# A change to a kernel

A Trainium2 kernel in Tile for eight cores. Each change is traced through the code before it is run; then its result is given, and at the end why.

## The inputs

From the reference program:

~~~python
kernel_name = 'mk_sandwich_d1_jaxref_r8_28a12d'
~~~

The reference program's inputs, by name, type and shape, before any split over the cores:

~~~text
L0_attn_x: bfloat16 [8, 512, 128]
L0_attn_ln_g: bfloat16 [128]
L0_attn_ln_b: bfloat16 [128]
L0_attn_W_in: bfloat16 [128, 512]
L0_attn_conv_w: bfloat16 [256, 1, 4]
L0_attn_conv_b: bfloat16 [256]
L0_attn_W_xp: bfloat16 [256, 40]
L0_attn_W_dt: bfloat16 [8, 256]
L0_attn_dt_bias: bfloat16 [256]
L0_attn_A_log: bfloat16 [256, 16]
L0_attn_D_skip: bfloat16 [256]
L0_attn_W_out: bfloat16 [256, 128]
L0_ffn_W_router: bfloat16 [128, 8]
L0_ffn_b_router: bfloat16 [8]
L0_ffn_W1: bfloat16 [8, 128, 512]
L0_ffn_b1: bfloat16 [8, 512]
L0_ffn_W2: bfloat16 [8, 512, 128]
L0_ffn_b2: bfloat16 [8, 128]
~~~

## The kernel

This version passes the check below. Lines that stand in the diff are not repeated here, as marked.

~~~python
import concourse.bass as bass
from concourse import mybir
dt = mybir.dt
F32, F32R, BF, FH = dt.float32, dt.float32r, dt.bfloat16, dt.float16
ACT = mybir.ActivationFunctionType
OP = mybir.AluOpType
ET = mybir.EngineType
BIG = 1e20
EPS = 1e-5
NCH = 4
T = 128
LNEXP = "natural_log_exp_and_others"
def input_shard_spec():
    return {"L0_attn_x": (("core_a", "core_b", "hbm"), None, None)}
def kernel(tc, ins, outs):
    nc = tc.nc
    out = outs[0]
    x = ins["L0_attn_x"]
    V, S, G, PE = nc.vector, nc.scalar, nc.gpsimd, nc.tensor
    with (
        tc.sbuf_pool(name="w", bufs=1) as wp,
# ... lines 22 to 27 stand in the diff
    ):
# ... lines 29 to 57 stand in the diff
        wrl = wp.tile([128, 8], BF, name="wrl")
        brt = wp.tile([1, 8], BF, name="brt")
        w2 = wp.tile([128, 32, 128], BF, name="w2")
        b2 = wp.tile([1, 1024], BF, name="b2")
        def load_ffn():
            nc.sync.dma_start(out=w1[:], in_=ins["L0_ffn_W1"].rearrange("e i f -> i e f"))
            nc.sync.dma_start(
                out=w1l[:],
                in_=ins["L0_ffn_W1"][:, 127:128, :].rearrange("e i f -> i e f").broadcast_to([128, 8, 512]),
            )
            nc.sync.dma_start(out=wr[:], in_=ins["L0_ffn_W_router"][:, :])
            nc.sync.dma_start(out=wrl[:], in_=ins["L0_ffn_W_router"][127:128, :].broadcast_to([128, 8]))
# ... lines 70 to 81 stand in the diff
        V.memset(xnT[:, 0:3].bitcast(F32), 0.0)
        wxr = wp.tile([128, 2, 128], F32R, name="wxr")
        V.memset(wxr[:].bitcast(F32), 0.0)
        epsc = wp.tile([128, 2], F32, name="epsc")
        V.memset(epsc[:, 0:1], EPS)
        V.memset(epsc[:, 1:2], EPS * EPS)
        onesr = wp.tile([1, 128], F32R, name="onesr")
# ... lines 89 to 103 stand in the diff
            S.activation(l[:], var_ap, ACT.Ln, bias=epsc[:, b:b + 1], scale=scale)
# ... lines 105 to 211 stand in the diff
                PE.transpose(ps[:, h, :], du[:, h, tsl(c)], ident[:])
# ... lines 213 to 256 stand in the diff
                nc.sync.dma_start(out=w1[127:128, :, :], in_=ins["L0_ffn_b1"].rearrange("(o e) f -> o e f", o=1))
        def wr_prep():
            V.tensor_tensor(wrf[:], wr[:], wrl[:], op=OP.subtract)
# ... lines 260 to 266 stand in the diff
            c, j = divmod(s, 8)
            return c, j // 4, j % 4
        def mm_a(s):
            c, h, g = sg(s)
            ps = bank("a", bufs=2)
            for j in range(4):
# ... lines 273 to 279 stand in the diff
            c, h, g = sg(s)
            ps = bank("b", bufs=2)
            PE.matmul(ps[:], lhsT=duT[c][:, h, :], rhs=dBt[c][:, g * 4:g * 4 + 4, :].rearrange("p n t -> p (n t)"), start=True, stop=(c == 0))
# ... lines 283 to 304 stand in the diff
            if h == 0 and g == 0:
                PY[c] = bank("y", [128, 2, T])
            for j in range(4):
                PE.matmul(PY[c][:, h, :], lhsT=id16[:], rhs=Q[s][:, j, :], start=(g == 0 and j == 0), stop=False)
            if g == 3:
                PE.matmul(PY[c][:, h, :], lhsT=dD[:, h, :], rhs=xc[:, h, tsl(c)], start=False, stop=True)
        P = [dict() for _ in range(NCH)]
        def stats(src):
            s6 = cp.tile([128, 6], F32, name="s6")
            V.bn_stats(s6[:], src)
            s2 = cp.tile([128, 2], F32, name="s2")
            V.bn_aggr(s2[:], s6[:])
            r = cp.tile([128, 1], F32, name="r")
            rstd(r[:], s2[:, 1:2], 1)
            return s2, r
        def p_yz(c):
            yz = cp.tile([128, 2, T], F32R, name="yz")
            V.tensor_tensor(yz[:], PY[c][:], sz[:, :, tsl(c)], op=OP.mult)
            P[c]["yz"] = yz
        def p_out(c):
            ps = bank("m", [128, 128])
            for h in range(2):
                PE.matmul(ps[:], lhsT=P[c]["yz"][:, h, :], rhs=wo[:, h, :], start=(h == 0), stop=False)
            PE.matmul(ps[:], lhsT=identb[:], rhs=xn0[:, c, :], start=False, stop=True)
            P[c]["o"] = ps
        def p_ln3(c):
            P[c]["s3"] = stats(P[c]["o"][:])
        def p_x1(c):
# ... lines 333 to 341 stand in the diff
            V.memset(xf[:, 127:128], 1.0)
            V.tensor_scalar(xf[:, 0:127], P[c]["x1"][:, 0:127], s2[:, 0:1], r[:], op0=OP.subtract, op1=OP.mult)
            P[c]["xf"] = xf
        def p_xt(c):
            ps = bank("m", [128, 128])
            PE.transpose(ps[:], P[c]["xf"][:], ident[:])
            xfb = cp.tile([128, 128], BF, name="xfb")
            S.activation(xfb[:], ps[:], ACT.Copy)
            xfT = cp.tile([128, 128], F32, name="xfT")
            V.tensor_copy(xfT[:], ps[:])
            P[c]["xfb"], P[c]["xfT"] = xfb, xfT
        def p_lg(c):
            ps = bank("m", [128, 8])
            PE.matmul(ps[:], lhsT=P[c]["xfT"][:], rhs=wrf[:], start=True, stop=True)
            P[c]["lgp"] = ps
        def p_r1(c):
            lg = cp.tile([128, 8], F32, name="lg")
            V.tensor_copy(lg[:], P[c]["lgp"][:])
            m8 = cp.tile([128, 8], F32, name="m8")
            V.max(m8[:], lg[:])
            nm = cp.tile([128, 1], F32, name="nm")
            V.tensor_scalar(nm[:], m8[:, 0:1], -1.0, None, op0=OP.mult)
            el = cp.tile([128, 8], F32, name="el")
            S.activation(el[:], lg[:], ACT.Exp, bias=nm[:])
            P[c]["r"] = (lg, m8, el)
        def p_r2(c):
            lg, m8, el = P[c]["r"]
            em = cp.tile([128, 8], F32, name="em")
            sm = cp.tile([128, 1], F32, name="sm")
            V.scalar_tensor_tensor(em[:], lg[:], m8[:, 1:2], el[:], op0=OP.is_ge, op1=OP.mult, accum_out=sm[:])
            ri = cp.tile([128, 1], F32, name="ri")
            V.reciprocal(ri[:], sm[:])
            wt = cp.tile([128, 8], F32, name="wt")
            V.tensor_scalar(wt[:], em[:], ri[:], None, op0=OP.mult)
            dW = cp.tile([128, 8, 128], BF, name="dW")
            P[c]["wt"], P[c]["dW"] = wt, dW
        def p_dw(c, g):
            sel(P[c]["dW"][:, g * 4:g * 4 + 4], P[c]["wt"][:, g * 4:g * 4 + 4].unsqueeze(2).broadcast_to([128, 4, 128]), 4)
        def p_l1(c, e, tag="h", eng="S"):
            ps = bank(tag, [128, 4, 128], bufs=2 if tag in "ab" else 1)
            for f in range(4):
                PE.matmul(ps[:, f, :], lhsT=w1[:, e, f * 128:(f + 1) * 128], rhs=P[c]["xfb"][:], start=True, stop=True)
            hr = sp.tile([128, 4, 128], BF, name="hr")
            if eng == "S":
                S.activation(hr[:], ps[:], ACT.Relu)
            else:
                V.tensor_scalar(hr[:], ps[:], 0.0, None, op0=OP.max)
            P[c]["hr", e] = hr
        def p_l2(c, e):
            eh, e4 = divmod(e, 4)
            if e4 == 0:
                ps = bank("e", [128, 4, 128])
                P[c]["E", eh] = ps
                PE.matmul(ps[:].rearrange("p e d -> p (e d)"), lhsT=onesb[:], rhs=b2[:, eh * 512:(eh + 1) * 512], start=True, stop=False)
            ps = P[c]["E", eh]
            for f in range(4):
                PE.matmul(ps[:, e4, :], lhsT=P[c]["hr", e][:, f, :], rhs=w2[:, e * 4 + f, :], start=False, stop=(f == 3 and e4 == 3))
        def p_ye(c, eh):
            if eh == 0:
                P[c]["ye"] = cp.tile([128, 8, 128], BF, name="ye")
            S.activation(P[c]["ye"][:, eh * 4:eh * 4 + 4, :], P[c]["E", eh][:], ACT.Copy)
        def p_cmb(c):
            ps = bank("m", [128, 128])
# ... lines 405 to 464 stand in the diff
                    at(sl + 9 + e, p_l2, c, e)
                    if e % 4 == 3:
                        at(sl + 9 + e, p_ye, c, e // 4)
                at(sl + 7, p_r1, c)
                at(sl + 8, p_r2, c)
# ... lines 470 to 480 stand in the diff
            if s + 2 < NS:
# ... lines 482 to 492 stand in the diff
        mine = outb[:].rearrange("p c d -> p (c d)")
        with tc.collective(replica_groups=[list(range(8))], shared_outs=[every[:]], sems=1) as cc:
            (recv,) = cc.sems
            cc.remote_dma_broadcast_einops(every[:], mine, remote_sem=recv, repeat="R p f -> S p R f")
            cc.wait_inc(recv, 16, acquire=[every[:]])
        nc.sync.dma_start(
            out=out.rearrange("b (c p) d -> p b c d", p=128),
            in_=every[:].rearrange("p b (c d) -> p b c d", d=128),
        )
~~~

## The check

Each version is built for the chip and then run in the instruction-level simulator with its race detector on. The run must end, and the outputs must be finite and agree with the reference within bounds. A version can fail by a data race, a semaphore race, a deadlock, NaN or inf, wrong values, a read of memory that it has not written, or a refusal by the build. The simulator fills memory that was never written with NaN and refuses most reads of bytes that still belong to an earlier tile. Tile gives a tile its slot at its first write; tiles of one tag take their slots in the order in which the code first writes them, while other ready work may be reordered; a deadlock over slots is found when the kernel is built.

## Change 1, to the kernel above

~~~diff
--- before.py
+++ after.py
@@ -22,6 +22,7 @@
         tc.sbuf_pool(name="f", bufs=1) as fp,
         tc.sbuf_pool(name="ch", bufs=2) as cp,
         tc.sbuf_pool(name="sc", bufs=3) as sp,
+        tc.sbuf_pool(name="ac", bufs=5) as ap_,
         tc.psum_pool(name="ps", bufs=1) as pp,
         tc.tile_pool(name="dr", bufs=1, space=bass.MemoryType.DRAM) as dp,
         tc.manual_schedule(engines={ET.PE, ET.Activation, ET.DVE, ET.Pool}),
@@ -29,29 +30,41 @@
         def bank(tag, shape=(128, 512), dtype=F32, bufs=1):
             return pp.tile(list(shape), dtype, name="ps_" + tag, tag=tag, bufs=bufs)
         x_sb = fp.tile([128, NCH, 128], BF, name="x_sb")
-        nc.sync.dma_start(out=x_sb[:], in_=x[0].rearrange("(c p) d -> p c d", p=128))
+        xv = x[0].rearrange("(c p) d -> p c d", p=128)
+        nc.sync.dma_start(out=x_sb[:, 0, :], in_=xv[:, 0, :])
         win = wp.tile([128, 512], BF, name="win")
-        nc.scalar.dma_start(out=win[:], in_=ins["L0_attn_W_in"][:, :])
+        nc.sync.dma_start(out=win[:], in_=ins["L0_attn_W_in"][:, :])
         cwr = wp.tile([128, 1024], BF, name="cwr")
         nc.sync.dma_start(
             out=cwr[:],
             in_=ins["L0_attn_conv_w"].rearrange("d o k -> o (d k)").broadcast_to([128, 1024]),
         )
-        rows = wp.tile([6, 128], BF, name="rows")
-        nc.scalar.dma_start(out=rows[4:6, :], in_=ins["L0_attn_D_skip"].rearrange("(h p) -> h p", p=128))
-        nc.sync.dma_start(out=rows[2:3, :], in_=ins["L0_attn_ln_g"].rearrange("(h p) -> h p", p=128))
-        nc.sync.dma_start(out=rows[3:4, :], in_=ins["L0_attn_ln_b"].rearrange("(h p) -> h p", p=128))
-        nc.sync.dma_start(out=rows[0:2, :], in_=ins["L0_attn_conv_b"].rearrange("(h p) -> h p", p=128))
+        alog = wp.tile([128, 2, 16], BF, name="alog")
+        nc.sync.dma_start(out=alog[:], in_=ins["L0_attn_A_log"].rearrange("(h p) n -> p h n", p=128))
         wxp = wp.tile([128, 2, 40], BF, name="wxp")
         nc.sync.dma_start(out=wxp[:], in_=ins["L0_attn_W_xp"].rearrange("(h p) n -> p h n", p=128))
         wdt = wp.tile([8, 256], BF, name="wdt")
         nc.sync.dma_start(out=wdt[:], in_=ins["L0_attn_W_dt"][:, :])
-        dtrow = wp.tile([1, 256], BF, name="dtrow")
-        nc.sync.dma_start(out=dtrow[:], in_=ins["L0_attn_dt_bias"].rearrange("(o d) -> o d", o=1))
-        alog = wp.tile([128, 2, 16], BF, name="alog")
-        nc.sync.dma_start(out=alog[:], in_=ins["L0_attn_A_log"].rearrange("(h p) n -> p h n", p=128))
-        wout = wp.tile([128, 2, 128], BF, name="wout")
-        nc.scalar.dma_start(out=wout[:], in_=ins["L0_attn_W_out"].rearrange("(h p) n -> p h n", p=128))
+        nc.sync.dma_start(out=x_sb[:, 1:NCH, :], in_=xv[:, 1:NCH, :])
+        onesf = wp.tile([128, 128], F32, name="onesf")
+        G.memset(onesf[:], 1.0)
+        ident = wp.tile([128, 128], F32, name="ident")
+        def sel(out_ap, in_ap, n):
+            G.affine_select(
+                out=out_ap, in_=in_ap,
+                pattern=[[0, n], [-1, 128]] if n > 1 else [[-1, 128]],
+                compare_op=OP.is_equal, fill=0.0, base=0, channel_multiplier=1,
+            )
+        vec = wp.tile([128, 6], F32, name="vec")
+        convb, lng, lnb, dsk = vec[:, 0:2], vec[:, 2:3], vec[:, 3:4], vec[:, 4:6]
+        nc.gpsimd.dma_start(out=lng, in_=ins["L0_attn_ln_g"].rearrange("(p o) -> p o", o=1))
+        nc.gpsimd.dma_start(out=lnb, in_=ins["L0_attn_ln_b"].rearrange("(p o) -> p o", o=1))
+        sel(ident[:], onesf[:], 1)
+        nc.gpsimd.dma_start(out=convb, in_=ins["L0_attn_conv_b"].rearrange("(h p) -> p h", p=128))
+        identb = wp.tile([128, 128], BF, name="identb")
+        G.tensor_copy(identb[:], ident[:])
+        dtr = wp.tile([1, 256], F32R, name="dtr")
+        nc.gpsimd.dma_start(out=dtr[:], in_=ins["L0_attn_dt_bias"].rearrange("(o d) -> o d", o=1))
         w1 = wp.tile([128, 8, 512], BF, name="w1")
         w1l = wp.tile([128, 8, 512], BF, name="w1l")
         wr = wp.tile([128, 8], BF, name="wr")
@@ -70,12 +83,6 @@
             nc.sync.dma_start(out=brt[:], in_=ins["L0_ffn_b_router"].rearrange("(o e) -> o e", o=1))
             nc.sync.dma_start(out=w2[:], in_=ins["L0_ffn_W2"].rearrange("e (f p) d -> p (e f) d", p=128))
             nc.sync.dma_start(out=b2[:], in_=ins["L0_ffn_b2"].rearrange("(o e) d -> o (e d)", o=1))
-        def sel(out_ap, in_ap, n):
-            G.affine_select(
-                out=out_ap, in_=in_ap,
-                pattern=[[0, n], [-1, 128]] if n > 1 else [[-1, 128]],
-                compare_op=OP.is_equal, fill=0.0, base=0, channel_multiplier=1,
-            )
         wz0 = wp.tile([128, 512], BF, name="wz0")
         V.memset(wz0[:], 0.0)
         xnT = fp.tile([128, 3 + 512], F32R, name="xnT")
@@ -89,15 +96,14 @@
         V.memset(onesr[:].bitcast(F32), 1.0)
         onesb = wp.tile([1, 128], BF, name="onesb")
         V.memset(onesb[:], 1.0)
-        onesf = wp.tile([128, 128], F32, name="onesf")
-        G.memset(onesf[:], 1.0)
-        ident = wp.tile([128, 128], F32, name="ident")
-        sel(ident[:], onesf[:], 1)
-        identb = wp.tile([128, 128], BF, name="identb")
-        G.tensor_copy(identb[:], ident[:])
+        dbf = fp.tile([128, 2, 512], BF, name="dbf")
+        for h in range(2):
+            V.memset(dbf[:, h].rearrange("p (c t) -> p c t", t=T)[:, :, 0], BIG)
         pw = bank("h")
-        for i in range(9):
-            PE.matmul(pw[:], lhsT=wz0[:, 0:128], rhs=wz0[:], start=True, stop=True)
+        def warm(n):
+            for i in range(n):
+                PE.matmul(pw[:], lhsT=wz0[:, 0:128], rhs=wz0[:], start=True, stop=True)
+        warm(8)
         S.preload_act_table_set(LNEXP)
         def rstd(out_ap, var_ap, w, scale=1.0, b=0):
             l = cp.tile([128, w], F32, name="lnv", tag=f"lnv{w}")
@@ -105,107 +111,207 @@
             S.activation(out_ap, l[:], ACT.Exp, scale=-0.5)
         st = fp.tile([128, NCH, 6], F32, name="st")
         mv = fp.tile([128, NCH, 2], F32, name="mv")
-        for c in range(NCH):
-            V.bn_stats(st[:, c, :], x_sb[:, c, :])
-        for c in range(NCH):
-            V.bn_aggr(mv[:, c, :], st[:, c, :])
         rr = fp.tile([128, NCH], F32, name="rr")
         r1 = fp.tile([128, NCH], F32, name="r1")
-        rstd(rr[:], mv[:, :, 1], NCH, scale=1.0 + EPS, b=1)
+        xh = fp.tile([128, NCH, 128], F32, name="xh")
         wf = wp.tile([128, 4, 256], F32R, name="wf")
         cwv = cwr[:].rearrange("p (d k) -> p k d", k=4)
-        for k in range(4):
-            G.tensor_tensor(wf[:, k, :], win[:, 0:256], cwv[:, k, :], op=OP.mult)
         wz = wp.tile([128, 256], F32R, name="wz")
-        V.tensor_copy(wz[:], win[:, 256:512])
-        xh = fp.tile([128, NCH, 128], F32, name="xh")
-        psx = bank("a", bufs=2)
-        for c in range(NCH):
-            V.tensor_scalar(xh[:, c, :], x_sb[:, c, :], mv[:, c, 0:1], rr[:, c:c + 1], op0=OP.subtract, op1=OP.mult)
-        psv = bank("m", [128, 6], BF)
-        PE.transpose(psv[:], rows[:], identb[0:6, 0:6])
-        vec = wp.tile([128, 6], F32, name="vec")
-        V.tensor_copy(vec[:], psv[:])
-        convb, lng, lnb, dsk = vec[:, 0:2], vec[:, 2:3], vec[:, 3:4], vec[:, 4:6]
-        for c in range(NCH):
-            PE.transpose(psx[:, c * 128:(c + 1) * 128], xh[:, c, :], ident[:])
-        V.tensor_scalar(xnT[:, 3:515], psx[:], lng, lnb, op0=OP.mult, op1=OP.add)
-        rstd(r1[:], mv[:, :, 1], NCH)
         ea = wp.tile([128, 2, 16], F32, name="ea")
+        sz = fp.tile([128, 2, 512], F32, name="sz")
+        xc = fp.tile([128, 2, 512], F32R, name="xc")
+        def fold(eng, k):
+            eng.tensor_tensor(wf[:, k, :], win[:, 0:256], cwv[:, k, :], op=OP.mult)
+        def norm(eng, c):
+            eng.tensor_scalar(xh[:, c, :], x_sb[:, c, :], mv[:, c, 0:1], rr[:, c:c + 1], op0=OP.subtract, op1=OP.mult)
+        V.bn_stats(st[:, 0, :], x_sb[:, 0, :])
+        V.bn_aggr(mv[:, 0, :], st[:, 0, :])
+        rstd(rr[:, 0:1], mv[:, 0, 1:2], 1, scale=1.0 + EPS, b=1)
         S.activation(ea[:], alog[:], ACT.Exp)
         S.preload_act_table_set("silu_and_others")
-        sz = fp.tile([128, 2, 512], F32, name="sz")
-        xc = fp.tile([128, 2, 512], F32R, name="xc")
-        for h in range(2):
-            ps = bank("b", bufs=2)
-            PE.matmul(ps[:], lhsT=wz[:, h * 128:(h + 1) * 128], rhs=xnT[:, 3:515], start=True, stop=True)
-            S.activation(sz[:, h, :], ps[:], ACT.Silu)
-            ps = bank("a", bufs=2)
-            for k in range(4):
-                PE.matmul(ps[:], lhsT=wf[:, k, h * 128:(h + 1) * 128], rhs=xnT[:, k:k + 512], start=(k == 0), stop=(k == 3))
-            S.activation(xc[:, h, :], ps[:], ACT.Silu, bias=convb[:, h:h + 1])
+        fold(G, 2)
+        norm(V, 0)
+        psx0 = bank("a", [128, 128], bufs=2)
+        PE.transpose(psx0[:], xh[:, 0, :], ident[:])
+        pst = bank("m", [8, 256], BF)
+        for h in range(2):
+            PE.transpose(pst[:, h * 128:(h + 1) * 128], wxp[:, h, 0:8], identb[:])
+        warm(2)
+        fold(V, 0)
+        V.tensor_scalar(xnT[:, 3:131], psx0[:], lng, lnb, op0=OP.mult, op1=OP.add)
+        fold(G, 3)
+        fold(V, 1)
         wxt = wp.tile([8, 256], BF, name="wxt")
-        pst = bank("m", [8, 256], BF)
-        for h in range(2):
-            PE.transpose(pst[:, h * 128:(h + 1) * 128], wxp[:, h, 0:8], identb[:])
-        V.tensor_copy(wxt[:], pst[:])
+        S.activation(wxt[:], pst[:], ACT.Copy)
+        psc = bank("y")
+        for h in range(2):
+            PE.matmul(psc[:, h * 256:(h + 1) * 256], lhsT=wxt[:, h * 128:(h + 1) * 128], rhs=wdt[:], start=True, stop=True)
         wc = wp.tile([128, 2, 256], F32R, name="wc")
-        psc = bank("y")
-        for h in range(2):
-            PE.matmul(psc[:, h * 256:(h + 1) * 256], lhsT=wxt[:, h * 128:(h + 1) * 128], rhs=wdt[:], start=True, stop=True)
-        V.tensor_copy(wc[:].rearrange("p h d -> p (h d)"), psc[:])
-        dtr = wp.tile([1, 256], F32R, name="dtr")
-        V.tensor_copy(dtr[:], dtrow[:])
         V.tensor_copy(wxr[:, :, 0:16], wxp[:, :, 24:40])
         V.tensor_copy(wxr[:, :, 16:32], wxp[:, :, 8:24])
+        S.activation(wc[:].rearrange("p h d -> p (h d)"), psc[:], ACT.Copy)
+        psk0 = bank("b", [128, 2, 128], bufs=2)
+        for h in range(2):
+            for k in range(4):
+                PE.matmul(psk0[:, h, :], lhsT=wf[:, k, h * 128:(h + 1) * 128], rhs=xnT[:, k:k + 128], start=(k == 0), stop=(k == 3))
+            S.activation(xc[:, h, 0:128], psk0[:, h, :], ACT.Silu, bias=convb[:, h:h + 1])
         S.preload_act_table_set(LNEXP)
-        id16 = wp.tile([128, 128], FH, name="id16")
-        G.tensor_scalar(id16[:], ident[:], 16.0, None, op0=OP.mult)
         dA = wp.tile([128, 2, 16, 128], BF, name="dA")
         def dA_piece(h, g):
             sel(dA[:, h, g * 4:g * 4 + 4], ea[:, h, g * 4:g * 4 + 4].unsqueeze(2).broadcast_to([128, 4, 128]), 4)
         dA_piece(0, 0)
         dA_piece(0, 1)
-        dA_piece(0, 2)
-        dD = wp.tile([128, 2, 128], F32R, name="dD")
-        wo = wp.tile([128, 2, 128], F32R, name="wo")
+        for c in range(1, NCH):
+            V.bn_stats(st[:, c, :], x_sb[:, c, :])
+        for c in range(1, NCH):
+            V.bn_aggr(mv[:, c, :], st[:, c, :])
         delta = fp.tile([128, 2, 512], F32, name="delta")
         du = fp.tile([128, 2, 512], F32, name="du")
-        dbf = fp.tile([128, 2, 512], BF, name="dbf")
         a0 = fp.tile([128, NCH, 2, 16], F32, name="a0")
         duT = [None] * NCH
         pst8 = {}
+        ct = fp.tile([16, 512], FH, name="ct")
+        cd = [dp.tile([1, 16, T], FH, name=f"cd{c}") for c in range(NCH)]
+        bT = fp.tile([128, NCH, 16], F32, name="bT")
+        dBt, crep = {}, {}
         def tsl(c):
             return slice(c * T, (c + 1) * T)
-        def pre_a(c, tag):
+        def mm_p(c, tag):
             ps = bank(tag, [128, 2, T])
             for h in range(2):
                 for k in range(2):
                     PE.matmul(ps[:, h, :], lhsT=wc[:, k, h * 128:(h + 1) * 128], rhs=xc[:, k, tsl(c)], start=(k == 0), stop=False)
                 PE.matmul(ps[:, h, :], lhsT=dtr[0:1, h * 128:(h + 1) * 128], rhs=onesr[:], start=False, stop=True)
+            return ps
+        def mm_c(lo, hi, tag):
+            ps = bank(tag, [128, 512])
+            n = hi - lo
+            for k in range(2):
+                PE.matmul(ps[:, 0:n], lhsT=wxr[:, k, :], rhs=xc[:, k, lo:hi], start=(k == 0), stop=(k == 1))
+            return ps
+        def mm_bt(c0, c1, tag):
+            ps = bank(tag, [128, NCH, 16])
+            for c in range(c0, c1):
+                for k in range(2):
+                    PE.matmul(ps[:, c, :], lhsT=xc[:, k, tsl(c)], rhs=wxr[:, k, 16:32], start=(k == 0), stop=(k == 1))
+            return ps
+        def dB_piece(c, g):
+            if g == 0:
+                dBt[c] = cp.tile([128, 16, 128], F32R, name="dB")
+            sel(dBt[c][:, g * 4:g * 4 + 4], bT[:, c, g * 4:g * 4 + 4].unsqueeze(2).broadcast_to([128, 4, 128]), 4)
+        def store_c(c):
+            nc.sync.dma_start(out=cd[c][0], in_=ct[:, tsl(c)])
+        def load_c(c):
+            crep[c] = cp.tile([128, 16, T], FH, name="crep")
+            nc.sync.dma_start(
+                out=crep[c][:].rearrange("p n t -> p (n t)"),
+                in_=cd[c][:].rearrange("c n t -> c (n t)").broadcast_to([128, 16 * T]),
+            )
+        psC = mm_c(0, T, "e")
+        V.tensor_scalar(ct[:, 0:T], psC[0:16, 0:T], 1.0 / 16, None, op0=OP.mult)
+        store_c(0)
+        load_c(0)
+        psB = mm_bt(0, 1, "m")
+        V.tensor_copy(bT[:, 0:1], psB[:, 0:1])
+        ps0 = mm_p(0, "y")
+        m0 = cp.tile([128, 2, T], F32, name="spm")
+        p0 = cp.tile([128, 2, T], F32, name="spr")
+        V.tensor_scalar(p0[:], ps0[:], 0.0, None, op0=OP.max)
+        V.scalar_tensor_tensor(m0[:], p0[:], -2.0, ps0[:], op0=OP.mult, op1=OP.add)
+        e0 = cp.tile([128, 2, T], F32, name="spe")
+        S.activation(e0[:], m0[:], ACT.Exp)
+        l0 = cp.tile([128, 2, T], F32, name="spl")
+        for h in range(2):
+            S.activation(l0[:, h], e0[:, h], ACT.Ln, bias=1.0)
+        dB_piece(0, 0)
+        rstd(rr[:, 1:NCH], mv[:, 1:NCH, 1], NCH - 1, scale=1.0 + EPS, b=1)
+        lo0 = cp.tile([128, 2, T], F32, name="splo")
+        V.tensor_scalar(lo0[:], e0[:], -0.5, 1.0, op0=OP.mult, op1=OP.add)
+        V.tensor_tensor(lo0[:], lo0[:], e0[:], op=OP.mult)
+        duT[0] = fp.tile([128, 2, 128], F32R, name="duT0")
+        psd = [bank("m", [128, 128]), bank("e", [128, 128])]
+        for h in range(2):
+            V.tensor_tensor(l0[:, h], l0[:, h], e0[:, h], op=OP.min)
+            V.tensor_tensor(l0[:, h], l0[:, h], lo0[:, h], op=OP.max)
+            V.tensor_tensor(delta[:, h, 0:T], p0[:, h], l0[:, h], op=OP.add)
+            S.activation(dbf[:, h, 1:T], delta[:, h, 1:T], ACT.Copy)
+            V.tensor_tensor(du[:, h, 0:T], delta[:, h, 0:T], xc[:, h, 0:T].bitcast(F32), op=OP.mult)
+        norm(G, 1)
+        dB_piece(0, 1)
+        dA_piece(0, 2)
+        wrf = wp.tile([128, 8], F32, name="wrf")
+        brf = wp.tile([1, 8], F32, name="brf")
+        xn0 = fp.tile([128, NCH, 128], BF, name="xn0")
+        outb = fp.tile([128, NCH, 128], BF, name="outb")
+        dD = wp.tile([128, 2, 128], F32R, name="dD")
+        wo = wp.tile([128, 2, 128], F32R, name="wo")
+        id16 = wp.tile([128, 128], FH, name="id16")
+        def late_weights():
+            nc.gpsimd.dma_start(out=wz[:], in_=ins["L0_attn_W_in"][:, 256:512])
+            nc.gpsimd.dma_start(out=dsk, in_=ins["L0_attn_D_skip"].rearrange("(h p) -> p h", p=128))
+            nc.gpsimd.dma_start(out=wo[:], in_=ins["L0_attn_W_out"].rearrange("(h p) n -> p h n", p=128))
+        R = {}
+        def rest_ln():
+            norm(G, 2)
+            norm(V, 3)
+            ps = bank("h", [128, 384])
+            for c in range(1, NCH):
+                PE.transpose(ps[:, (c - 1) * 128:c * 128], xh[:, c, :], ident[:])
+            V.tensor_scalar(xnT[:, 131:515], ps[:], lng, lnb, op0=OP.mult, op1=OP.add)
+        def rest_mm():
+            for h, tg in ((0, "y"), (1, "e")):
+                ps = bank(tag=tg)
+                for k in range(4):
+                    PE.matmul(ps[:, 0:384], lhsT=wf[:, k, h * 128:(h + 1) * 128], rhs=xnT[:, 128 + k:512 + k], start=(k == 0), stop=(k == 3))
+                R["c", h] = ps
+            for h, tg in ((0, "m"), (1, "h")):
+                ps = bank(tg)
+                PE.matmul(ps[:], lhsT=wz[:, h * 128:(h + 1) * 128], rhs=xnT[:, 3:515], start=True, stop=True)
+                R["z", h] = ps
+        def rest_silu():
+            S.preload_act_table_set("silu_and_others")
+            for h in range(2):
+                S.activation(xc[:, h, T:512], R["c", h][:, 0:384], ACT.Silu, bias=convb[:, h:h + 1])
+            for h in range(2):
+                S.activation(sz[:, h, :], R["z", h][:], ACT.Silu)
+            S.preload_act_table_set(LNEXP)
+        def rest_bc():
+            ps = mm_c(T, 512, "e")
+            V.tensor_scalar(ct[:, T:512], ps[0:16, 0:384], 1.0 / 16, None, op0=OP.mult)
+            ps = mm_bt(1, NCH, "m")
+            V.tensor_copy(bT[:, 1:NCH], ps[:, 1:NCH])
+            for c in range(1, NCH):
+                store_c(c)
+            load_c(1)
+        def r1_all():
+            rstd(r1[:], mv[:, :, 1], NCH)
+        def pre_a(c):
+            ps = mm_p(c, "h")
             m = cp.tile([128, 2, T], F32, name="spm")
             S.activation(m[:], ps[:], ACT.Abs)
+            p = cp.tile([128, 2, T], F32, name="spr")
+            S.activation(p[:], ps[:], ACT.Relu)
             e = cp.tile([128, 2, T], F32, name="spe")
             S.activation(e[:], m[:], ACT.Exp, scale=-1.0)
+            pst8[c] = [p, e]
+        def pre_b(c):
+            p, e = pst8[c]
             l = cp.tile([128, 2, T], F32, name="spl")
             S.activation(l[:], e[:], ACT.Ln, bias=1.0)
-            pst8[c] = (ps, e, l)
-        def pre_b(c):
-            ps, e, l = pst8[c]
             lo = cp.tile([128, 2, T], F32, name="splo")
-            V.tensor_scalar(lo[:], e[:], -0.5, 1.0, op0=OP.mult, op1=OP.add)
-            V.tensor_tensor(lo[:], lo[:], e[:], op=OP.mult)
+            S.activation(lo[:], e[:], ACT.Square, scale=0.5 ** 0.5)
+            G.tensor_tensor(lo[:], e[:], lo[:], op=OP.subtract)
+            pst8[c] += [l, lo]
+        def pre_c(c):
+            p, e, l, lo = pst8[c]
             V.tensor_tensor(l[:], l[:], e[:], op=OP.min)
             V.tensor_tensor(l[:], l[:], lo[:], op=OP.max)
-            V.scalar_tensor_tensor(delta[:, :, tsl(c)], ps[:], 0.0, l[:], op0=OP.max, op1=OP.add)
-        def pre_c(c):
-            S.activation(dbf[:, :, tsl(c)], delta[:, :, tsl(c)], ACT.Copy)
-            V.tensor_tensor(du[:, :, tsl(c)], delta[:, :, tsl(c)], xc[:, :, tsl(c)].bitcast(F32), op=OP.mult)
-            if c > 0:
-                V.tensor_tensor(
-                    a0[:, c], ea[:], delta[:, :, c * T:c * T + 1].broadcast_to([128, 2, 16]), op=OP.mult)
-                S.activation(a0[:, c], a0[:, c], ACT.Exp, scale=-1.0)
-            V.memset(dbf[:, :, c * T:c * T + 1], BIG)
+            V.tensor_tensor(delta[:, :, tsl(c)], p[:], l[:], op=OP.add)
+            S.activation(dbf[:, :, c * T + 1:(c + 1) * T], delta[:, :, c * T + 1:(c + 1) * T], ACT.Copy)
+            G.tensor_tensor(du[:, :, tsl(c)], delta[:, :, tsl(c)], xc[:, :, tsl(c)].bitcast(F32), op=OP.mult)
+            V.tensor_tensor(
+                a0[:, c], ea[:], delta[:, :, c * T:c * T + 1].broadcast_to([128, 2, 16]), op=OP.mult)
+            S.activation(a0[:, c], a0[:, c], ACT.Exp, scale=-1.0)
         def pre_d(c, tag):
             ps = bank(tag, [128, 2, 128])
             for h in range(2):
@@ -213,44 +319,6 @@
             t = fp.tile([128, 2, 128], F32R, name=f"duT{c}")
             S.activation(t[:], ps[:], ACT.Copy)
             duT[c] = t
-        pre_a(0, "h")
-        psC = bank("b", bufs=2)
-        for k in range(2):
-            PE.matmul(psC[:], lhsT=wxr[:, k, :], rhs=xc[:, k, :], start=(k == 0), stop=(k == 1))
-        ct = fp.tile([16, 512], FH, name="ct")
-        S.activation(ct[:], psC[0:16, :], ACT.Copy, scale=1.0 / 16)
-        cd = dp.tile([NCH, 16, T], FH, name="cd")
-        nc.sync.dma_start(out=cd[:].rearrange("c n t -> n c t"), in_=ct[:].rearrange("n (c t) -> n c t", c=NCH))
-        psBT = bank("e", [128, NCH, 16])
-        for c in range(NCH):
-            for k in range(2):
-                PE.matmul(psBT[:, c, :], lhsT=xc[:, k, tsl(c)], rhs=wxr[:, k, 16:32], start=(k == 0), stop=(k == 1))
-        bT = fp.tile([128, NCH, 16], F32, name="bT")
-        V.tensor_copy(bT[:], psBT[:])
-        dBt = {}
-        def dB_piece(c, g):
-            if g == 0:
-                dBt[c] = cp.tile([128, 16, 128], F32R, name="dB")
-            sel(dBt[c][:, g * 4:g * 4 + 4], bT[:, c, g * 4:g * 4 + 4].unsqueeze(2).broadcast_to([128, 4, 128]), 4)
-        dB_piece(0, 0)
-        dB_piece(0, 1)
-        crep = {}
-        def load_c(c):
-            crep[c] = cp.tile([128, 16, T], FH, name="crep")
-            nc.sync.dma_start(
-                out=crep[c][:].rearrange("p n t -> p (n t)"),
-                in_=cd[c:c + 1].rearrange("c n t -> c (n t)").broadcast_to([128, 16 * T]),
-            )
-        load_c(0)
-        load_ffn()
-        load_c(1)
-        pre_b(0)
-        pre_c(0)
-        pre_d(0, "m")
-        wrf = wp.tile([128, 8], F32, name="wrf")
-        brf = wp.tile([1, 8], F32, name="brf")
-        xn0 = fp.tile([128, NCH, 128], BF, name="xn0")
-        outb = fp.tile([128, NCH, 128], BF, name="outb")
         def w1_piece(e):
             V.tensor_tensor(w1[:, e, :], w1[:, e, :], w1l[:, e, :], op=OP.subtract)
             if e == 7:
@@ -260,7 +328,7 @@
             V.tensor_copy(brf[:], brt[:])
             nc.sync.dma_start(out=wrf[127:128, :], in_=brf[:])
         def xn0_piece(c):
-            G.tensor_scalar(xn0[:, c, :], x_sb[:, c, :], mv[:, c, 0:1], r1[:, c:c + 1], op0=OP.subtract, op1=OP.mult)
+            V.tensor_scalar(xn0[:, c, :], x_sb[:, c, :], mv[:, c, 0:1], r1[:, c:c + 1], op0=OP.subtract, op1=OP.mult)
         NS = NCH * 8
         A, B_, H, Q, CAR, PY = {}, {}, {}, {}, {}, {}
         def sg(s):
@@ -273,7 +341,7 @@
                 PE.matmul(ps[:, j * T:(j + 1) * T], lhsT=dA[:, h, g * 4 + j, :], rhs=dbf[:, h, tsl(c)], start=True, stop=True)
             A[s] = ps
         def exp_a(s):
-            a = sp.tile([128, 512], F32, name="a")
+            a = ap_.tile([128, 512], F32, name="a")
             S.activation(a[:], A[s][:], ACT.Exp, scale=-1.0)
             A[s] = a
         def mm_b(s):
@@ -283,22 +351,32 @@
             if c > 0:
                 PE.matmul(ps[:].rearrange("p (n t) -> p n t", t=T)[:, :, 0], lhsT=identb[:], rhs=CAR[c - 1][:, h, g * 4:g * 4 + 4], start=False, stop=True)
             B_[s] = ps
+        NP = [2, 3, 3, 2]
+        H32, H16 = {}, {}
+        def hview(s):
+            c, h, g = sg(s)
+            return H32[(c, h)][:, g, :] if g < NP[c] else H16[(c, h)][:, g - NP[c], :]
         def scan(s):
             c, h, g = sg(s)
             if g == 0:
-                H[(c, h)] = sp.tile([128, 4, 512], F32, name="hs")
-            V.tensor_tensor_scan(H[(c, h)][:, g, :], A[s][:], B_[s][:], 0.0, op0=OP.mult, op1=OP.add)
+                H32[(c, h)] = sp.tile([128, 3, 512], F32, name="hs")
+            if g == NP[c]:
+                H16[(c, h)] = sp.tile([128, 2, 512], FH, name="hh")
+            V.tensor_tensor_scan(hview(s), A[s][:], B_[s][:], 0.0, op0=OP.mult, op1=OP.add)
             if g == 3 and c + 1 < NCH:
                 if h == 0:
                     CAR[c] = cp.tile([128, 2, 16], BF, name="carry")
-                V.tensor_tensor(
-                    CAR[c][:, h, :],
-                    H[(c, h)][:].rearrange("p g (n t) -> p (g n) t", t=T)[:, :, T - 1],
-                    a0[:, c + 1, h, :], op=OP.mult)
+                k = NP[c]
+                for t, lo, hi in ((H32[(c, h)], 0, k), (H16[(c, h)], k, 4)):
+                    V.tensor_tensor(
+                        CAR[c][:, h, lo * 4:hi * 4],
+                        t[:, 0:hi - lo].rearrange("p g (n t) -> p (g n) t", t=T)[:, :, T - 1],
+                        a0[:, c + 1, h, lo * 4:hi * 4], op=OP.mult)
         def qmul(s):
             c, h, g = sg(s)
-            q = sp.tile([128, 4, T], FH, name="q")
-            G.tensor_tensor(q[:].rearrange("p n t -> p (n t)"), H[(c, h)][:, g, :], crep[c][:, g * 4:g * 4 + 4, :].rearrange("p n t -> p (n t)"), op=OP.mult)
+            eng = G if g < NP[c] else V
+            q = sp.tile([128, 4, T], FH, name="q", bufs=6)
+            eng.tensor_tensor(q[:].rearrange("p n t -> p (n t)"), hview(s), crep[c][:, g * 4:g * 4 + 4, :].rearrange("p n t -> p (n t)"), op=OP.mult)
             Q[s] = q
         def ysum(s):
             c, h, g = sg(s)
@@ -333,9 +411,10 @@
             s2, r = P[c]["s3"]
             x1 = sp.tile([128, 128], F32, name="x1")
             V.tensor_scalar(x1[:], P[c]["o"][:], s2[:, 0:1], r[:], op0=OP.subtract, op1=OP.mult)
-            V.tensor_tensor(x1[:], x1[:], x_sb[:, c, :], op=OP.add)
+            (V if c == NCH - 1 else G).tensor_tensor(x1[:], x1[:], x_sb[:, c, :], op=OP.add)
             P[c]["x1"] = x1
-            P[c]["s4"] = stats(x1[:])
+        def p_ln4(c):
+            P[c]["s4"] = stats(P[c]["x1"][:])
         def p_xf(c):
             s2, r = P[c]["s4"]
             xf = cp.tile([128, 128], F32, name="xf")
@@ -405,60 +484,105 @@
             for e in range(8):
                 PE.matmul(ps[:], lhsT=P[c]["dW"][:, e, :], rhs=P[c]["ye"][:, e, :], start=(e == 0), stop=(e == 7))
             P[c]["M"] = ps
-            P[c]["s5"] = stats(ps[:])
+        def p_ln5(c):
+            P[c]["s5"] = stats(P[c]["M"][:])
         def p_fin(c):
             s2, r = P[c]["s5"]
             of = cp.tile([128, 128], F32, name="of")
             V.tensor_scalar(of[:], P[c]["M"][:], s2[:, 0:1], r[:], op0=OP.subtract, op1=OP.mult)
-            V.tensor_tensor(outb[:, c, :], of[:], P[c]["x1"][:], op=OP.add)
-        prog = {}
+            (V if c == NCH - 1 else G).tensor_tensor(outb[:, c, :], of[:], P[c]["x1"][:], op=OP.add)
+        prog, early = {}, {}
         def at(s, fn, *a):
             prog.setdefault(s, []).append((fn, a))
         for i, (h, g) in enumerate([(0, 3), (1, 0), (1, 1), (1, 2), (1, 3)]):
             at(i, dA_piece, h, g)
         at(0, dB_piece, 0, 2)
         at(1, dB_piece, 0, 3)
-        for c, s0, tg in ((1, 0, "h"), (2, 2, "e"), (3, 4, "h")):
-            at(s0, pre_a, c, tg)
-            at(s0 + 1, pre_b, c)
-            at(s0 + 2, pre_c, c)
-            at(s0 + 3, pre_d, c, "m")
-        for c in range(1, NCH):
+        at(0, rest_ln)
+        at(1, late_weights)
+        at(1, rest_mm)
+        at(2, rest_silu)
+        at(2, lambda: G.tensor_scalar(id16[:], ident[:], 16.0, None, op0=OP.mult))
+        at(3, rest_bc)
+        at(3, load_ffn)
+        at(4, r1_all)
+        for h in range(2):
+            at(3, lambda h=h: sel(dD[:, h, :], dsk[:, h:h + 1].broadcast_to([128, 128]), 1))
+        at(4, pre_a, 1)
+        at(4, pre_b, 1)
+        at(5, pre_c, 1)
+        at(6, pre_d, 1, "m")
+        for g in range(4):
+            at(4 + g, dB_piece, 1, g)
+        for c in range(NCH):
+            at(4 + c, xn0_piece, c)
+        for e in range(8):
+            at(6 + e // 2, w1_piece, e)
+        at(11, wr_prep)
+        for c in range(2, NCH):
+            b = 8 * (c - 1)
+            at(b + 1, pre_a, c)
+            at(b + 2, pre_b, c)
+            at(b + 3, pre_c, c)
+            at(b + 4, pre_d, c, "m")
             for g in range(4):
-                at(8 * (c - 1) + 4 + g, dB_piece, c, g)
-            if c >= 2:
-                at(8 * (c - 1) + 2, load_c, c)
-        for h in range(2):
-            at(3 + h, lambda h=h: sel(dD[:, h, :], dsk[:, h:h + 1].broadcast_to([128, 128]), 1))
-        at(5, lambda: S.activation(wo[:], wout[:], ACT.Copy))
-        for c in range(NCH):
-            at(6 + c, xn0_piece, c)
-        for e in range(8):
-            at(4 + e, w1_piece, e)
-        at(12, wr_prep)
+                at(b + 4 + g, dB_piece, c, g)
+            at(b + 2, load_c, c)
+        ylist, qv = {}, {}
+        for s in range(NCH * 8):
+            c, h, g = sg(s)
+            if c == 0:
+                y = max(5, s + 3)
+            elif s == 8:
+                y = 11
+            else:
+                y = s + 2
+            ylist.setdefault(y, []).append(s)
+            if g >= NP[c]:
+                qv.setdefault(s if s == NS - 1 else max(4, s + 1), []).append(s)
         for c in range(NCH):
             sl = 8 * c + 7
-            at(sl + 2, p_yz, c)
-            at(sl + 3, p_out, c)
-            at(sl + 3, p_ln3, c)
-            at(sl + 4, p_x1, c)
-            at(sl + 5, p_xf, c)
-            at(sl + 6, p_xt, c)
-            at(sl + 7, p_lg, c)
+            d = 1 if c == 0 else 0
             last = c == NCH - 1
-            if not last:
+            at(sl + 2 + d, p_yz, c)
+            at(sl + 3 + d, p_out, c)
+            at(sl + 3 + d, p_ln3, c)
+            at(sl + 4 + d, p_x1, c)
+            at(sl + 5, p_ln4, c)
+            at(sl + 5 + d, p_xf, c)
+            at(sl + 6 + d, p_xt, c)
+            if c < 2:
+                at(sl + 7 + d, p_lg, c)
                 for e in range(8):
                     at(sl + 7 + e, p_l1, c, e)
                     at(sl + 8 + e, p_l2, c, e)
                     if e % 4 == 3:
                         at(sl + 8 + e, p_ye, c, e // 4)
+                at(sl + 7 + d, p_r1, c)
+                at(sl + 8 + d, p_r2, c)
+                at(sl + 9 + d, p_dw, c, 0)
+                at(sl + 10 + d, p_dw, c, 1)
+                at(sl + 16, p_cmb, c)
+                at(sl + 16, p_ln5, c)
+                at(sl + 17, p_fin, c)
+            elif c == 2:
+                at(sl + 6, p_lg, c)
                 at(sl + 7, p_r1, c)
+                tags = ["h", "h", "h", "a", "h", "a", "h", "a"]
+                off = [7, 7, 8, 8, 8, 8, 9, 9]
+                for e in range(8):
+                    at(sl + off[e], p_l1, c, e, tags[e])
+                    at(sl + off[e] + 1, p_l2, c, e)
+                    if e % 4 == 3:
+                        at(sl + off[e] + 1, p_ye, c, e // 4)
                 at(sl + 8, p_r2, c)
-                at(sl + 9, p_dw, c, 0)
-                at(sl + 10, p_dw, c, 1)
-                at(sl + 16, p_cmb, c)
-                at(sl + 17, p_fin, c)
+                at(sl + 8, p_dw, c, 0)
+                at(sl + 8, p_dw, c, 1)
+                at(sl + 10, p_cmb, c)
+                at(sl + 11, p_ln5, c)
+                at(sl + 11, p_fin, c)
             else:
+                at(sl + 7, p_lg, c)
                 tags = ["h", "a", "b", "a", "b", "h", "a", "b"]
                 for e in range(8):
                     at(sl + 7 + e, p_l1, c, e, tags[e], "S" if e % 2 == 0 else "V")
@@ -470,11 +594,16 @@
                 at(sl + 9, p_dw, c, 0)
                 at(sl + 9, p_dw, c, 1)
                 at(sl + 17, p_cmb, c)
+                at(sl + 17, p_ln5, c)
                 at(sl + 17, p_fin, c)
         mm_a(0)
-        exp_a(0)
-        mm_b(0)
-        mm_a(1)
+        for h in range(2):
+            PE.transpose(psd[h][:], du[:, h, 0:T], ident[:])
+            S.activation(duT[0][:, h, :], psd[h][:], ACT.Copy)
+            if h == 0:
+                exp_a(0)
+                mm_b(0)
+                mm_a(1)
         for s in range(0, max(max(prog), NS + 2) + 1):
             if s + 1 < NS:
                 mm_b(s + 1)
@@ -482,11 +611,14 @@
                 mm_a(s + 2)
             if s + 1 < NS:
                 exp_a(s + 1)
-            if 0 <= s - 2 < NS:
-                ysum(s - 2)
             if s < NS:
                 scan(s)
-                qmul(s)
+                if sg(s)[2] < NP[sg(s)[0]]:
+                    qmul(s)
+            for t in qv.get(s, []):
+                qmul(t)
+            for t in ylist.get(s, []):
+                ysum(t)
             for fn, a in prog.get(s, []):
                 fn(*a)
         every = fp.tile([128, 8, NCH * 128], BF, name="every")
~~~

### Trace

1. Hunks in diff order.
 - Pool `ac` (bufs=5).
 - Loads reordered. `rows`, `dtrow` and `wout` are dropped; `vec`, `dtr` come by gpsimd DMA; `onesf`, `ident`, `sel` move up.
 - `dbf` BIG columns are set early; `warm(8)`, later `warm(2)`, write `pw` (bank h).
 - Prologue is cut to chunk 0: `psx0` (a), `pst` (m), `psc` (y), `psk0` (b), `psC` (e), `psB` (m), `ps0` (y), `psd` (m, e). Chunks 1 to 3 go to `rest_*`, `pre_a..pre_d`.
 - `cd` becomes four DRAM tiles. `xn0_piece` moves to V.
 - `exp_a` uses `ap_`. `scan` splits into `hs` [128,3,512] F32 and `hh` [128,2,512] FH by `NP = [2, 3, 3, 2]`. Carry is two ops, `q` has 6 bufs, and some qmuls go to V.
 - LN stats split into `p_ln4`, `p_ln5`; adds go to G, but for the last chunk's, which stay on V.
 - Much of the `at(...)` schedule is renumbered, with `qv` and `ylist` tables.

2. Casting loads. `dtr` (F32R), `vec` (F32), `wz`, `wo` (F32R) come from inputs that land in BF tiles by sync DMA. The Trainium skill's DMA page ties a cast to the gpsimd issue path, and all four use `nc.gpsimd.dma_start`. Closed. The names `convb`, `lng`, `lnb`, `dsk` are slices of `vec`, each written before its reader (`dsk` at iteration 1, `dD` sel at 3).

3. Prologue reads. Does `psk0` see all of its input? It reads `xnT[:, k:k + 128]`, k=0..3, so columns 0..130; 0:3 is memset and `xnT[:, 3:131]` is written just before. `rest_mm` reads 128..514, and 131:515 comes from `rest_ln`. `mm_a(0)` reads `dbf[:, 0, 0:128]`: column 0 from the memset, 1:T from the `h == 0` Copy. Closed.

4. Softplus. Chunk 0: `m0 = -2*relu + ps = -|ps|`, one PSUM operand in the scalar_tensor_tensor. `lo = e(1 - e/2)`. In `pre_b`, Square with scale 0.5**0.5 gives e²/2, then G subtracts from e: the same value, with SBUF operands only. Legal and equal.

5. Bank m with bufs=1. Order: `p_out(0)` at 11, `pre_d(2)` at 12, and `p_x1(0)` at 12 is appended after `pre_d(2)`. Can PE wait for a V read that is behind it? PE's transpose needs V's `p_x1(0)` read of the bank. V's path there needs `scan(12)`, `qmul(11)`, and `r` from iteration 11; none needs that transpose. No cycle. Later: `pre_d(3)` 20 after `p_x1(1)` 19; `p_cmb(2)` 33, `p_fin(2)` 34 ahead of `p_out(3)` in the same list.

6. `hr` with 3 bufs for c=2 (sl=23). prog[31] holds p_l2 e0, e1, then p_l1 e2, e3, e4, e5: the fourth hr waits for p_l2(e2) in prog[32]. PE has only p_l1(e5)'s matmuls (bank a, free), and `ysum(30)` before it, so PE reaches p_l2(e2) without S. Closed.

7. `q` with 6 bufs. Writes run 0, 1, 4, 2, 3, 5; iteration 5 fills the sixth and then ysums 0, 1, 2. Next, 6 at iteration 7 finds freed slots. Each ysum follows its qmul: s=2 qmul 4, ysum 5; s=11 qmul 12, ysum 13; s=31 qmul 31, ysum 33. PY[1] starts at 11, after `p_yz(0)` at 10. Closed.

8. `hs`/`hh` indices. c=0: g=0,1 in H32, g=2,3 in H16[0,1]. c=1: g=0..2 and H16[0]. `hview` matches, and the carry slices `t[:, 0:hi - lo]` cover written pieces only. `hh` is live from s=2 to qmul at 4; the next is at 6. Closed.

9. The carry's other operand. `scan` says `if g == 3 and c + 1 < NCH:` and multiplies by `a0[:, c + 1, h, lo * 4:hi * 4]`. Who writes `a0` before that? The only writers printed are in `pre_c`: `V.tensor_tensor(a0[:, c], ea[:], delta[:, :, c * T:...])` and the in-place Exp.
 - Old schedule: `pre_c(1)` at s0+2 = 2, before `scan(3)` at 3; `pre_c(2)` at 4, `pre_c(3)` at 6, before scans 11 and 19.
 - New schedule: `at(4, pre_a, 1)`, `at(5, pre_c, 1)`. `scan(3)` runs in iteration 3 with c=0, h=0, g=3, reading `a0[:, 1, 0, 0:8]` and then `[8:16]`. Its writer is two iterations later.
 - Middle and last: c=2 has b=8, `pre_c(2)` at 11; the loop calls `scan(s)` before `prog.get(s)`, so `scan(11)` reads `a0[:, 2, 0]` first. c=3: `pre_c(3)` at 19, behind `scan(19)`.
 - h=1 scans (7, 15, 23) come after the writers; only h=0 is early.

10. Could another line close it? `a0 = fp.tile(...)` has no memset, and chunk 1's `delta` cannot exist by iteration 3: `rest_silu` is at 2, and `mm_p(1)` is only in `pre_a(1)` at 4. The manual schedule covers DVE, so V keeps code order and the carry stays ahead of the write; moving it later would also cross a write-after-read. The full body of `scan` and of `pre_c` is printed, so no unseen line stands between. The read is the very first access of the tile `a0`.

11. Effect. `CAR[0][:, 0]` is built from bytes never written, and `mm_b(8)` at iteration 7 feeds them to PE. If the read were let through, NaN would spread into B for chunk 1 and from there to the output.

12. Remaining places. `dB_piece(1, 0)` at 4 follows `bT` from `rest_bc` at 3. `dA_piece(0, 3)` at 0 precedes `mm_a(3)` at 1. `w1_piece` at 6 to 9 precedes `p_l1(0, 0)` at 14; `p_xt(0)` at 14 is listed ahead of it. `load_c(2)` at 10 takes the slot of `crep[0]`, last read by qmul(7) at 8. All in order.

13. Weighing. Banks, slots and casts close. The early read of `a0` in the h=0 carry is certain on every schedule and comes first at `scan(3)`. A read of never-written memory is the expected report; NaN is the alternative face of the same fault.

Verdict before the run: it reads memory that it has not written, or goes out of bounds (chance of passing: 4 in 100).

### Result

The version read memory that it had not written, or went out of bounds.

~~~text
concourse.bass_interp.WorkerFailure: Worker process crashed during simulation: 1 (exit code 1), 2 (exit code 1), 3 (exit code 1), 4 (exit code 1), 5 (exit code 1), 6 (exit code 1), 7 (exit code 1), 8 (exit code 1)
Worker 1 raised RuntimeError: Attempt to read data for sbuf tensor a0_236 (id: 47) accessed memory that's uninitialized
(The other workers' errors are in this exception's `raised`, and on stderr.)
~~~

## Trying a fix

Step 9 found it: worker 1's "uninitialized" read of `a0_236` is the `h == 0` carry in `scan(3)`, ahead of `pre_c(1)` at 5. Scans 11 and 19 slip alike. Moving both halves' carries to scans 8c+6 and 8c+7 repairs all three chunks and keeps the new schedule.

~~~diff
--- before.py
+++ after.py
@@ -364,5 +364,6 @@
                 H16[(c, h)] = sp.tile([128, 2, 512], FH, name="hh")
             V.tensor_tensor_scan(hview(s), A[s][:], B_[s][:], 0.0, op0=OP.mult, op1=OP.add)
-            if g == 3 and c + 1 < NCH:
+            if h == 1 and g >= 2 and c + 1 < NCH:
+                h = g - 2
                 if h == 0:
                     CAR[c] = cp.tile([128, 2, 16], BF, name="carry")
~~~

The first half's carry now runs at scans 6, 14 and 22, after `pre_c` at 5, 11 and 19, and before `mm_b(8)`, `mm_b(16)` and `mm_b(24)` at 7, 15 and 23. The second half stays at 7, 15 and 23. The three `hs` and `hh` buffers hold their longer lives, and the two `carry` buffers suffice. The remaining risk is a hidden fault in the rest of the large reordering, or fp16 state exceeding the error bounds. Chance of passing: 85 in 100.

The patched version passed the check.

The run confirms that the patched version passes the check; it was not run on a chip. The patch cures the fault: the `h == 0` carry now follows the write of `a0` and still precedes its first reader. What it gives up is slack: that carry comes three scans later, so its `hs` and `hh` tiles live longer and the value is made one iteration before `mm_b` takes it. No hunk of change 1 was tested alone.

## Why change 1 failed

The rule, that unwritten memory may as a rule not be read, comes from the message and the stated check. Before the change the schedule table itself protected the carry: it placed each `pre_c` ahead of the scan that used its result. By the code a chip would be harmed as well (not run): the carry would multiply by leftover SBUF bytes and send them into chunk 1's scan.

The trace in hindsight. The forecast before the run was right. Steps 9 and 10 decided it, the second by closing the escape through another writer or a memset. The result settles step 13's alternative: the read itself was refused, so NaN never had to reach an output. The patched version passed, so no fault that this check reports was hidden behind the first. Step 2 misnames some issue paths: `L0_attn_W_in`, `L0_attn_W_out` and `L0_attn_D_skip` landed in their BF tiles by `nc.scalar.dma_start` before the change, not by sync DMA; its finding that the casting loads go by gpsimd still holds. Step 3 gives too small a range for `rest_mm`: its `wz` matmuls read `xnT[:, 3:515]`, so columns 3 to 130 as well, which the chunk 0 write had already filled; the step's finding stands.

To carry over. When a schedule table is renumbered, list for every call left hard-wired in the main loop the operands it reads, and compare each writer's new iteration with that call, counting that the loop body runs before the iteration's table entries.
